# A change to a kernel

A Trainium2 kernel in raw Bass. Each change is traced through the code before it is run; then its result is given, and at the end why.

## The inputs

From the reference program:

~~~python
kernel_name = 'mk_conv_preact_d2_conv_nchw1024_r2_9e8e17'
~~~

The reference program's inputs, by name, type and shape:

~~~text
x: float32 [16, 512, 32, 32]
L0_conv_W: float32 [8, 64, 576]
L0_conv_b: float32 [8, 64]
L1_conv_conv1_w: float32 [128, 512]
L1_conv_conv1_b: float32 [128]
L1_conv_bn1_g: float32 [128]
L1_conv_bn1_b: float32 [128]
L1_conv_bn1_m: float32 [128]
L1_conv_bn1_v: float32 [128]
L1_conv_off_w: float32 [18, 128, 3, 3]
L1_conv_off_b: float32 [18]
L1_conv_dconv_w: float32 [128, 128, 3, 3]
L1_conv_dconv_b: float32 [128]
L1_conv_bn2_g: float32 [128]
L1_conv_bn2_b: float32 [128]
L1_conv_bn2_m: float32 [128]
L1_conv_bn2_v: float32 [128]
L1_conv_conv2_w: float32 [512, 128]
L1_conv_conv2_b: float32 [512]
L1_conv_bn3_g: float32 [512]
L1_conv_bn3_b: float32 [512]
L1_conv_bn3_m: float32 [512]
L1_conv_bn3_v: float32 [512]
~~~

## The kernel

This version passes the check below. Parts that the changes do not touch are left out, as marked.

~~~python
import concourse.bass as bass
from concourse import mybir
from contextlib import ExitStack
def build_program(nc, x, w_group, b_group, w_in, w_off, b_off, w_def, w_out, bn, eye, fold, blocks, offset_fold,
                  grid, tables, out):
    f32, f16, i32, u32 = mybir.dt.float32, mybir.dt.float16, mybir.dt.int32, mybir.dt.uint32
    ALU = mybir.AluOpType
    ACT = mybir.ActivationFunctionType
    IMAGES, CHANNELS, HEIGHT, WIDTH = 16, 512, 32, 32
    PIX = HEIGHT * WIDTH
    HALF = PIX // 2
    HROWS = HEIGHT // 2
    QUADS = CHANNELS // 128
    GROUPS = 8
    GIN = CHANNELS // GROUPS
    TAPS = 9
    PITCH = WIDTH + 2
    PLANE = PITCH * (HEIGHT + 2)
    TILES = 9
    ROWS = TILES * 128
    HPLANE = PITCH * (HEIGHT + 3)
    NDX = ROWS + PITCH
    CH = 128
    OFFS = 2 * TAPS
    CHUNKS = 2 * TAPS
    SLOTS = CHUNKS
    SHIFT = 7
    RING = 3
    TBUFS = 3
    PER = 4
    ROW = 4 * CH
    COLS = PIX // GIN
    XBUFS = 4
    EPS = 1e-5
    ctx = ExitStack()
    with ctx:
        def sb(name, shape, dt):
            return ctx.enter_context(nc.sbuf_tensor("sb_" + name, shape, dt))
        def sem(name):
            return ctx.enter_context(nc.semaphore(name))
        xs = sb("xs", [128, XBUFS, QUADS, PIX], f32)
        split1 = sb("split1", [128, GROUPS, PLANE], f16)
        wg = sb("wg", [128, GROUPS, TAPS, 2 * GIN], f16)
# ... lines 44 to 53 left out
        w1_norm = sb("w1_norm", [128, QUADS * CH], f32)
        wo = sb("wo", [128, TAPS, 64], f16)
        wd = sb("wd", [128, TAPS * CH], f32)
        w2 = sb("w2", [128, QUADS * 128], f32)
        mid = sb("mid", [128, HALF], f32)
        res = sb("res", [128, QUADS, HALF], f32)
        eye_sb = sb("eye_sb", [128, 128], f32)
        blocks_sb = sb("blocks_sb", [128, 128], f32)
        fold_sb = sb("fold_sb", [128, GIN], f32)
        ofold_sb = sb("ofold_sb", [128, 2 * OFFS], f32)
        grid_sb = sb("grid_sb", [128, 8 * OFFS], f32)
        bias0 = sb("bias0", [128, GROUPS], f32)
        bias_off = sb("bias_off", [128, 1], f32)
        eps_sb = sb("eps_sb", [128, 1], f32)
        bn_sb = sb("bn_sb", [128, 6, 5], f32)
        bn_s = sb("bn_s", [128, 6], f32)
        bn_t = sb("bn_t", [128, 6], f32)
        bn_tmp = sb("bn_tmp", [128, 6], f32)
        raw2 = sb("raw2", [128, 2, 6], f32)
        sums1 = sb("sums1", [128, 2, QUADS], f32)
        mv2 = sb("mv2", [128, QUADS, 2], f32)
        gs1 = sb("gs1", [128, 6, QUADS], f32)
        gs2 = sb("gs2", [128, 6, QUADS], f32)
        h_bias = sb("h_bias", [128, 1], f32)
        pos = sb("pos", [128, 8 * OFFS], f32)
        posi = sb("posi", [128, 8 * OFFS], i32)
        posf = sb("posf", [128, 8 * OFFS], f32)
        posg = sb("posg", [128, 8 * OFFS], f32)
        frac = sb("frac", [128, 2, 8, TAPS, 2], f32)
        ridx = sb("ridx", [128, 2, 8, TAPS], i32)
        dx, dy, dxy = diff[:, 0:NDX], diff[:, NDX:NDX + ROWS], diff[:, NDX + ROWS:NDX + 2 * ROWS]
        offs_sb = w1_norm
        raw_wg = rows[:, :, :].rearrange("p a b -> p (a b)")[:, 0:GROUPS * TAPS * GIN]
        raw_wo = diff[:, 0:TAPS * OFFS]
        banks = [ctx.enter_context(nc.psum_tensor(f"bank{n}", [128, 512], f32)) for n in range(8)]
        pair_ps = banks[0:2]
        shuf_ps = (banks[2], banks[5])
        small_ps = banks[3]
        stat1_ps = small_ps[:, 0:2 * QUADS]
        stat2_ps = small_ps[:, 2 * QUADS:4 * QUADS]
        shift_ps = small_ps[:, 32:33]
        offT_ps = small_ps[:, 64:64 + 8 * OFFS]
        valT_ps = banks[4]
        def_ps = banks[6]
        out_ps = banks[7]
        weights_in = sem("weights_in")
        consts_in = sem("consts_in")
        pool_passed = sem("pool_passed")
        dve_passed = sem("dve_passed")
        zeroed = sem("zeroed")
        w_high = sem("w_high")
        w_rounded = sem("w_rounded")
        w_low = sem("w_low")
        bn_chain = sem("bn_chain")
        bn_sqrt = sem("bn_sqrt")
        x_loaded = [[sem(f"x_loaded{p}{q}") for q in range(QUADS)] for p in (0, 1)]
        sums_done = sem("sums_done")
        mean1_done = sem("mean1_done")
        read1_done = sem("read1_done")
        chain1 = sem("chain1")
# ... lines 114 to 149 left out
        val_done = sem("val_done")
        valT_done = sem("valT_done")
        val_out = sem("val_out")
        def_done = sem("def_done")
        d_out = sem("d_out")
        out_done = sem("out_done")
        relu_done = sem("relu_done")
        sum_done = sem("sum_done")
        stored = [sem(f"stored{n}") for n in range(QUADS)]
        N_CONSTS = 12
        POOL_GROUPS = 5
        def count(per, image, n):
            total = image * per + n
            return max(total, 0) if isinstance(image, int) else total
        def landed(image, c):
            return count(16 * CHUNKS // RING, image, 16 * (c // RING + 1))
        def run(eng, step):
            for t in (-2, -1, 0, 1):
                step(t, t % XBUFS, t >= 1, t >= 0, t >= -1, True)
            with eng.Fori(0, (IMAGES - 4) // XBUFS) as j:
                for k in range(2, 2 + XBUFS):
                    step(XBUFS * j + k, k % XBUFS, True, True, True, True)
            step(IMAGES - 2, (IMAGES - 2) % XBUFS, True, True, True, False)
            step(IMAGES - 1, (IMAGES - 1) % XBUFS, True, True, False, False)
            step(IMAGES, IMAGES % XBUFS, True, False, False, False)
        CONV_FIRST = {3: (3, 1), 4: (4, 0), 5: (4, 1), 6: (5, 0), 7: (5, 1), 8: (6, 1), 9: (7, 0),
                      12: (0, 1), 13: (1, 1)}
        CONV_THEN = {2: (3, 0), 7: (6, 0), 9: (7, 1), 11: (0, 0), 12: (1, 0), 16: (2, 0), 17: (2, 1)}
        NEXT_CONV = 11
        OUT_LATE = (6, 9)
        SHUFFLE = {5: (1, 0), 6: (1, 1), 8: (2, 0), 9: (2, 1), 10: (3, 0), 11: (3, 1), 15: (0, 0), 16: (0, 1)}
        NEXT_SHUFFLE = 12
        STATS = {2: 0, 7: 1, 10: 2, 12: 3}
        PARTS2 = (slice(0, 3), slice(3, 4))
        MEAN2, VAR2, ROOT2, SCALE2 = (11, 13), (11, 13), (11, 13), (12, 14)
        W1 = {13: (0, 1, 2), 14: (3,)}
        IN_CONV = {14: (0, 1), 15: (2, 3)}
        SHIFT_SLOT = 15
        H_SLOT = 16
        OFFSET = {17: 0, 0: 1, 1: 2, 2: 3}
        TABLE = {0: (1, 3), 1: (1, 3), 2: (0, 1, 3), 3: (1, 3)}
        TRANSPOSE_OFFSETS, COORDINATES = 3, 4
        SUMS = {0: 0, 2: 1, 4: 2, 5: 3}
        MEAN1, VAR1, ROOT1, SCALE1 = 6, 8, 8, 9
        APPLY = {9: 0, 11: 1, 13: 2, 15: 3}
        def tile_at(s, place):
            if place not in TABLE.get(s, ()):
                return None
            return sum(len(TABLE[r]) for r in TABLE if r < s) + TABLE[s].index(place)
        def plane(ap, row, col, nrows):
            v = ap[:, row * PITCH:(row + nrows) * PITCH]
            return v.rearrange("p (r c) -> p r c", c=PITCH)[:, :, col:col + WIDTH]
        def chunk_at(s, lag, t, tail, b):
            v = s - SHIFT - lag
            if v >= 0:
                return (t, 0, v) if b else (None, 0, 0)
            return (t - 1, 1, v + CHUNKS) if tail and v + CHUNKS >= 0 else (None, 0, 0)
        def outputs_at(s, lag, t, tail, b):
            for q in range(QUADS):
                image, back, c = chunk_at(s, lag + q, t, tail, b)
                if image is not None and c % TAPS == TAPS - 1:
                    yield image, back, c // TAPS, q
        block = ctx.enter_context(nc.Block())
        @block.sync
        def _(sp):
            def load_constants():
                sp.wait_ge(zeroed, 1)
                for dst, src in ((blocks_sb[:, :], blocks), (bias0[0:64, :], b_group), (bn_sb[:, :, :], bn),
                                 (fold_sb[:, :], fold), (w1[:, :], w_in), (bias_off[0:OFFS, :], b_off),
                                 (bias_off[64:64 + OFFS, :], b_off), (eye_sb[:, :], eye),
                                 (ofold_sb[:, :], offset_fold), (grid_sb[:, :], grid), (wd[:, :], w_def),
                                 (w2[:, :], w_out)):
                    sp.dma_start(dst, src).then_inc(consts_in, 16)
            def step(t, u, tail, b, a2, a1):
                new = t + 2
                if a1:
                    sp.wait_ge(sum_done, count(2 * QUADS, t - 2, 2 * QUADS))
                    sp.wait_ge(sums_done, count(2 * QUADS, t, 2 * QUADS))
                    for q in range(QUADS):
                        sp.dma_start(xs[:, (u + 2) % XBUFS, q, :], x[bass.ds(new, 1), q].rearrange("a p n -> (a p) n"))\
                          .then_inc(x_loaded[u % 2][q], 16)
                if not a2:
                    if a1:
                        load_constants()
                for s in range(SLOTS):
                    for m in [tile_at(s, place) for place in TABLE.get(s, ())] if b else ():
                        sp.wait_ge(tile_out, count(TILES, t, m + 1))
                        sp.dma_start(tables[u % 2][m * 128:(m + 1) * 128, :], table_sb[:, m % TBUFS, :])\
                          .then_inc(tile_stored[m % TBUFS], 16)
                    for image, _, half, q in outputs_at(s, 5, t, tail, b):
                        sp.wait_ge(sum_done, count(2 * QUADS, image, half * QUADS + q + 1))
                        dst = out[bass.ds(image, 1), q].rearrange("a p n -> (a p) n")
                        sp.dma_start(dst[:, half * HALF:(half + 1) * HALF], res[:, q, :]).then_inc(stored[q], 16)
            run(sp, step)
            for q in range(QUADS):
                sp.wait_ge(stored[q], 16 * IMAGES * 2)
        @block.gpsimd
        def _(pool):
            def step(t, u, tail, b, a2, a1):
                if not b:
                    return
                pool.wait_ge(pos_done, count(1, t, 1))
                for n in range(TBUFS):
                    pool.wait_ge(tile_stored[n], count(16 * TILES // TBUFS, t, 16 * TILES // TBUFS))
                for c in range(CHUNKS):
                    half, k = divmod(c, TAPS)
                    pool.wait_ge(val_done, count(CHUNKS, t, c - RING + 1))
                    pool.sem_inc(pool_passed, 1)
                    for i in range(PER):
                        pool.indirect_dma_start(
                            out=rows[:, (c % RING) * PER + i, :], out_offset=None, in_=tables[u % 2],
                            in_offset=bass.IndirectOffsetOnAxis(
                                ap=ridx[:, u % 2, half * PER + i, k:k + 1].bitcast(u32), axis=0),
                        ).then_inc(gathered[c % RING][i], 16)
            pool.wait_ge(weights_in, 3 * 16)
            for g in range(POOL_GROUPS, GROUPS):
                nc.gpsimd.tensor_copy(wg[:, g, :, 0:GIN], raw_wg[:, g * TAPS * GIN:(g + 1) * TAPS * GIN]
                                      .rearrange("p (k o) -> p k o", o=GIN)).then_inc(w_high, 1)
            run(pool, step)
        @block.scalar
        def _(act):
            for dst, src in ((raw_wg[0:64, :], w_group), (raw_wg[64:128, :], w_group), (raw_wo, w_off)):
                act.dma_start(dst, src).then_inc(weights_in, 16)
            def batch_norms():
                act.wait_ge(consts_in, 16 * N_CONSTS)
                act.wait_ge(zeroed, 2)
                nc.scalar.activation(bn_tmp[:, :], bn_sb[:, :, 3], ACT.Sqrt, bias=eps_sb[:, 0:1]).then_inc(bn_sqrt, 1)
                act.wait_ge(bn_chain, 4)
            def value_out(image, c):
                act.wait_ge(valT_done, count(CHUNKS, image, c + 1))
                act.wait_ge(def_done, count(CHUNKS, image, c - 1))
                nc.scalar.activation(valT[:, c % 2, :], valT_ps[:, :], ACT.Copy).then_inc(val_out, 1)
            def deform_out(image, half):
                act.wait_ge(def_done, count(CHUNKS, image, TAPS * (half + 1)))
                act.wait_ge(out_done, count(2 * QUADS, image, half * QUADS))
                nc.scalar.activation(mid[:, :], def_ps[:, :], ACT.Identity, bias=bn_t[:, 1:2],
                                     scale=bn_s[:, 1:2]).then_inc(d_out, 1)
            def relu_out(image, half, q):
                act.wait_ge(out_done, count(2 * QUADS, image, half * QUADS + q + 1))
                act.wait_ge(stored[q], count(32, image, 16 * half))
                nc.scalar.activation(res[:, q, :], out_ps[:, :], ACT.Relu, bias=bn_t[:, 2 + q:3 + q],
                                     scale=bn_s[:, 2 + q:3 + q]).then_inc(relu_done, 1)
            def conv_to_sbuf(image, g, half):
                act.wait_ge(conv_done, count(2 * GROUPS, image, 2 * g + half + 1))
                act.wait_ge(shuf_done, count(2 * QUADS, image, 2 * ((g - 3) // 2) + 2 if g >= 3 else 0))
                nc.scalar.activation(conv_sb[:, g % 3, half * HALF:(half + 1) * HALF], pair_ps[half][:, :],
                                     ACT.Identity, bias=bias0[:, g:g + 1]).then_inc(conv_out, 1)
            def step(t, u, tail, b, a2, a1):
                nxt, new = t + 1, t + 2
                un = (u + 2) % XBUFS
                def sum1(q, n):
                    act.wait_ge(x_loaded[u % 2][q], (new - u % 2) * 8 + 16)
                    if q == n == 0:
                        act.wait_ge(low1_done, count(2 * QUADS, new, 0))
                        act.wait_ge(mean1_done, count(1, new, 0))
                    act.wait_ge(sums_done, count(2 * QUADS, new, 2 * q + n))
                    nc.scalar.activation(norm1[:, :], xs[:, un, q, :], (ACT.Identity, ACT.Square)[n],
                                         accum_out=sums1[:, n, q:q + 1]).then_inc(sums_done, 1)
                def apply1(q):
                    act.wait_ge(scale1_done, count(1, new, 1))
                    act.wait_ge(low1_done, count(2 * QUADS, new, 2 * q))
                    nc.scalar.activation(norm1[:, :], xs[:, un, q, :], ACT.Identity, bias=gs1[:, 4, q:q + 1],
                                         scale=gs1[:, 3, q:q + 1]).then_inc(norm1_done, 1)
                def high1(q, e):
                    act.wait_ge(conv_done, count(2 * GROUPS, nxt, 4 * q + 4))
                    p = slice(64 * e, 64 * e + 64)
                    nc.scalar.activation(
                        plane(split1[p, 2 * q + e, :], 1, 1, HEIGHT),
                        xs[p, un, q, :].rearrange("p (r c) -> p r c", c=WIDTH), ACT.Identity,
                        bias=gs1[p, 4, q:q + 1], scale=gs1[p, 3, q:q + 1]).then_inc(norm1_done, 1)
                def root2(part):
                    quads = PARTS2[part]
                    act.wait_ge(var2_done, count(2, nxt, part + 1))
                    nc.scalar.activation(gs2[:, 2, quads], gs2[:, 1, quads], ACT.Sqrt, bias=eps_sb[:, 0:1])\
                      .then_inc(root2_done, 1)
                def scale_w1(q):
                    act.wait_ge(scale2_done, count(2, nxt, 1 + q // 3))
                    act.wait_ge(in_done, count(2, nxt, 0))
                    act.wait_ge(offT_done, count(1, t, 1))
                    w = slice(q * CH, (q + 1) * CH)
                    nc.scalar.activation(w1_norm[:, w], w1[:, w], ACT.Identity, scale=gs2[:, 3, q:q + 1])\
                      .then_inc(w1_done, 1)
                def h_out():
# ... lines 333 to 336 left out
                    for half in (0, 1):
                        act.wait_ge(in_done, count(2, nxt, half + 1))
                        nc.scalar.activation(
                            plane(h_sb[:, :], 1 + half * HROWS, 1, HROWS),
                            pair_ps[half][:, :].rearrange("p (r c) -> p r c", c=WIDTH), ACT.Relu,
                            bias=h_bias[:, 0:1], scale=bn_s[:, 0:1]).then_inc(h_done, 1)
                    act.wait_ge(h_done, count(2, nxt, 2))
                    act.wait_ge(off_done, count(1, nxt, 0))
                    nc.scalar.activation(h_split[:, 0, :], h_sb[:, :], ACT.Copy).then_inc(h_high, 1)
                def tile_to_sbuf(m):
                    act.wait_ge(tile_done, count(TILES, t, m + 1))
                    act.wait_ge(tile_stored[m % TBUFS], count(16 * TILES // TBUFS, t, 16 * (m // TBUFS)))
                    nc.scalar.activation(table_sb[:, m % TBUFS, :], shuf_ps[m % 2][:, :], ACT.Copy).then_inc(tile_out, 1)
                def offsets_out():
                    act.wait_ge(off_done, count(1, t, 1))
                    act.wait_ge(in_done, count(2, t, 2))
                    nc.scalar.activation(offs_sb[:, :], small_ps[:, :], ACT.Identity, bias=bias_off[:, 0:1])\
                      .then_inc(off_out, 1)
                for s in range(SLOTS):
                    if s == 0 and a2:
                        conv_to_sbuf(nxt, *CONV_THEN[SLOTS - 1])
                    if s - 1 in CONV_THEN and (a1 if s > NEXT_CONV else a2):
                        conv_to_sbuf(new if s > NEXT_CONV else nxt, *CONV_THEN[s - 1])
                    if a2 and s == H_SLOT:
                        h_out()
                    image, _, c = chunk_at(s, 3, t, tail, b)
                    if image is not None and c % TAPS == TAPS - 1:
                        deform_out(image, c // TAPS)
                    if a1 and not a2 and s == MEAN1:
                        batch_norms()
                    if b and s == TRANSPOSE_OFFSETS:
                        offsets_out()
                    if a1 and s == ROOT1:
                        act.wait_ge(var1_done, count(1, new, 1))
                        nc.scalar.activation(gs1[:, 2, :], gs1[:, 1, :], ACT.Sqrt, bias=eps_sb[:, 0:1])\
                          .then_inc(root1_done, 1)
                    if b and tile_at(s, 0) is not None:
                        tile_to_sbuf(tile_at(s, 0))
                    if a1 and s in SUMS:
                        sum1(SUMS[s], 0)
                    if s in CONV_FIRST and s not in OUT_LATE and (a1 if s >= NEXT_CONV else a2):
                        conv_to_sbuf(new if s >= NEXT_CONV else nxt, *CONV_FIRST[s])
                    image, _, c = chunk_at(s, 1, t, tail, b)
                    if image is not None:
# ... lines 381 to 389 left out
                    if a1 and s in APPLY:
                        apply1(APPLY[s])
                        high1(APPLY[s], 0)
                    if s in OUT_LATE and a2:
                        conv_to_sbuf(nxt, *CONV_FIRST[s])
                    if a1 and s in SUMS:
                        sum1(SUMS[s], 1)
                    if a1 and s in APPLY:
                        high1(APPLY[s], 1)
                    if b and tile_at(s, 3) is not None:
                        tile_to_sbuf(tile_at(s, 3))
            run(act, step)
        @block.vector
        def _(dve):
            nc.vector.memset(bias0[:, :], 0.0)
            nc.vector.memset(bias_off[:, :], 0.0).then_inc(zeroed, 1)
            nc.vector.memset(split1[:, :, :].rearrange("p a b -> p (a b)").bitcast(f32), 0.0)
            nc.vector.memset(wo[:, :, :].rearrange("p a b -> p (a b)").bitcast(f32), 0.0)
            nc.vector.memset(h_sb[:, :], 0.0)
            nc.vector.memset(eps_sb[:, :], EPS).then_inc(zeroed, 1)
            dve.wait_ge(weights_in, 3 * 16)
            for g in range(POOL_GROUPS):
                nc.vector.tensor_copy(wg[:, g, :, 0:GIN], raw_wg[:, g * TAPS * GIN:(g + 1) * TAPS * GIN]
                                      .rearrange("p (k o) -> p k o", o=GIN))
            dve.wait_ge(zeroed, 2)
            nc.vector.tensor_copy(wo[:, :, 0:OFFS], raw_wo.rearrange("p (k o) -> p k o", o=OFFS))\
              .then_inc(w_rounded, 1)
            dve.wait_ge(w_rounded, 1)
            for g in range(GROUPS):
                if g >= POOL_GROUPS:
                    dve.wait_ge(w_high, g - POOL_GROUPS + 1)
                nc.vector.tensor_tensor(wg[:, g, :, GIN:2 * GIN], raw_wg[:, g * TAPS * GIN:(g + 1) * TAPS * GIN]
                                        .rearrange("p (k o) -> p k o", o=GIN), wg[:, g, :, 0:GIN], ALU.subtract)
            nc.vector.tensor_tensor(wo[:, :, OFFS:2 * OFFS], raw_wo.rearrange("p (k o) -> p k o", o=OFFS),
                                    wo[:, :, 0:OFFS], ALU.subtract).then_inc(w_low, 1)
            dve.wait_ge(bn_sqrt, 1)
            nc.vector.reciprocal(bn_t[:, :], bn_tmp[:, :]).then_inc(bn_chain, 1)
            dve.wait_ge(bn_chain, 1)
            nc.vector.tensor_tensor(bn_s[:, :], bn_t[:, :], bn_sb[:, :, 0], ALU.mult)
            nc.vector.tensor_tensor(bn_tmp[:, :], bn_sb[:, :, 4], bn_sb[:, :, 2], ALU.subtract).then_inc(bn_chain, 1)
            dve.wait_ge(bn_chain, 2)
            nc.vector.tensor_tensor(bn_t[:, :], bn_tmp[:, :], bn_s[:, :], ALU.mult).then_inc(bn_chain, 1)
            dve.wait_ge(bn_chain, 3)
            nc.vector.tensor_tensor(bn_t[:, :], bn_t[:, :], bn_sb[:, :, 1], ALU.add).then_inc(bn_chain, 1)
            def step(t, u, tail, b, a2, a1):
                nxt, new = t + 1, t + 2
                def interpolate(image, parity, c):
                    half, k = divmod(c, TAPS)
                    first = (c % RING) * PER
                    for i in range(PER):
                        dve.wait_ge(gathered[c % RING][i], landed(image, c))
                        r = rows[:, first + i, :]
                        op = nc.vector.scalar_tensor_tensor(
                            r[:, 0:2 * CH], r[:, 2 * CH:4 * CH], frac[:, parity, half * PER + i, k, 0:1],
                            r[:, 0:2 * CH], ALU.mult, ALU.add)
                    op.then_inc(lerp_y, 1)
                    dve.wait_ge(valT_done, count(CHUNKS, image, c - 1))
                    dve.wait_ge(lerp_y, count(CHUNKS, image, c + 1))
                    for i in range(PER):
                        r = rows[:, first + i, :]
                        op = nc.vector.scalar_tensor_tensor(
                            val[:, c % 2, i * CH:(i + 1) * CH], r[:, CH:2 * CH],
                            frac[:, parity, half * PER + i, k, 1:2], r[:, 0:CH], ALU.mult, ALU.add)
                    op.then_inc(val_done, 1)
                def add_residual(image, buf, half, q):
                    dve.wait_ge(relu_done, count(2 * QUADS, image, half * QUADS + q + 1))
                    nc.vector.tensor_tensor(res[:, q, :], res[:, q, :],
                                            xs[:, buf, q, half * HALF:(half + 1) * HALF], ALU.add)\
                      .then_inc(sum_done, 1)
                def variance1():
                    dve.wait_ge(mean1_done, count(1, new, 1))
                    nc.vector.tensor_scalar(gs1[:, 0:2, :].rearrange("p a b -> p (a b)"), stat1_ps, 1.0 / PIX, None,
                                            ALU.mult).then_inc(read1_done, 1)
                    dve.wait_ge(read1_done, count(1, new, 1))
                    nc.vector.tensor_tensor(gs1[:, 5, :], gs1[:, 0, :], gs1[:, 0, :], ALU.mult).then_inc(chain1, 1)
                    dve.wait_ge(chain1, count(2, new, 1))
                    nc.vector.tensor_tensor(gs1[:, 1, :], gs1[:, 1, :], gs1[:, 5, :], ALU.subtract)\
                      .then_inc(var1_done, 1)
                def scale1():
                    dve.wait_ge(root1_done, count(1, new, 1))
                    nc.vector.reciprocal(gs1[:, 3, :], gs1[:, 2, :]).then_inc(chain1, 1)
                    dve.wait_ge(chain1, count(2, new, 2))
                    nc.vector.scalar_tensor_tensor(gs1[:, 4, :], gs1[:, 0, :], -1.0, gs1[:, 3, :], ALU.mult,
                                                   ALU.mult).then_inc(scale1_done, 1)
                def low1(q):
                    for e in (0, 1):
                        p, o = slice(64 * e, 64 * e + 64), slice(64 - 64 * e, 128 - 64 * e)
                        dve.wait_ge(norm1_done, count(3 * QUADS, new, 3 * q + e + 2))
                        nc.vector.tensor_tensor(
                            plane(split1[o, 2 * q + e, :], 1, 1, HEIGHT),
                            norm1[p, :].rearrange("p (r c) -> p r c", c=WIDTH),
                            plane(split1[p, 2 * q + e, :], 1, 1, HEIGHT), ALU.subtract).then_inc(low1_done, 1)
                def add_shuffled(image, buf, q, half):
                    dve.wait_ge(shuf_done, count(2 * QUADS, image, 2 * q + half + 1))
                    h = slice(half * HALF, (half + 1) * HALF)
                    nc.vector.tensor_tensor(xs[:, buf, q, h], shuf_ps[half][:, :], xs[:, buf, q, h], ALU.add)\
                      .then_inc(mid_done, 1)
                def statistics2(q):
                    dve.wait_ge(mid_done, count(2 * QUADS, nxt, 2 * q + 2))
                    for a in (0, 1):
                        op = nc.vector.bn_stats(raw2[:, a, :], xs[:, (u + 1) % XBUFS, q, a * HALF:(a + 1) * HALF])
                    op.then_inc(agg2_chain, 1)
                    dve.wait_ge(agg2_chain, count(2 * QUADS, nxt, 2 * q + 1))
                    dve.wait_ge(mean2_done, count(2, nxt, 0))
                    dve.sem_inc(dve_passed, 1)
                    nc.vector.bn_aggr(mv2[:, q, :], raw2[:, :, :]).then_inc(agg2_chain, 1)
                    dve.wait_ge(agg2_chain, count(2 * QUADS, nxt, 2 * q + 2))
                    nc.vector.scalar_tensor_tensor(mv2[:, q, 1:2], mv2[:, q, 0:1], mv2[:, q, 0:1], mv2[:, q, 1:2],
                                                   ALU.mult, ALU.add).then_inc(stats2_done, 1)
                def variance2(part):
                    quads = PARTS2[part]
                    dve.wait_ge(mean2_done, count(2, nxt, part + 1))
                    nc.vector.tensor_copy(gs2[:, 0:2, quads], stat2_ps.rearrange("p (q m) -> p m q", m=2)[:, :, quads])\
                      .then_inc(read2_done, 1)
                    dve.wait_ge(read2_done, count(2, nxt, part + 1))
                    nc.vector.tensor_tensor(gs2[:, 5, quads], gs2[:, 0, quads], gs2[:, 0, quads], ALU.mult)\
                      .then_inc(square2, 1)
                    dve.wait_ge(square2, count(2, nxt, part + 1))
                    nc.vector.tensor_tensor(gs2[:, 1, quads], gs2[:, 1, quads], gs2[:, 5, quads], ALU.subtract)\
                      .then_inc(var2_done, 1)
                def scale2(part):
                    quads = PARTS2[part]
                    dve.wait_ge(root2_done, count(2, nxt, part + 1))
                    nc.vector.reciprocal(gs2[:, 3, quads], gs2[:, 2, quads]).then_inc(recip2, 1)
                    dve.wait_ge(recip2, count(2, nxt, part + 1))
                    nc.vector.scalar_tensor_tensor(gs2[:, 4, quads], gs2[:, 0, quads], -1.0, gs2[:, 3, quads],
                                                   ALU.mult, ALU.mult).then_inc(scale2_done, 1)
                def bias_of_h():
                    dve.wait_ge(shift_done, count(1, nxt, 1))
                    nc.vector.tensor_scalar(h_bias[:, :], shift_ps, bn_s[:, 0:1], bn_t[:, 0:1], ALU.mult, ALU.add)\
                      .then_inc(bias_done, 1)
# ... lines 521 to 533 left out
                def coordinates():
                    dve.wait_ge(offT_done, count(1, t, 1))
                    nc.vector.tensor_tensor(pos[:, :], offT_ps[:, :], grid_sb[:, :], ALU.add).then_inc(pos_chain, 1)
                    dve.wait_ge(pos_chain, count(8, t, 1))
                    nc.vector.tensor_scalar(pos[:, :], pos[:, :], -1.0, float(HEIGHT), ALU.max, ALU.min)\
                      .then_inc(pos_chain, 1)
                    dve.wait_ge(pos_chain, count(8, t, 2))
                    nc.vector.tensor_copy(posi[:, :], pos[:, :]).then_inc(pos_chain, 1)
                    dve.wait_ge(pos_chain, count(8, t, 3))
                    nc.vector.tensor_copy(posf[:, :], posi[:, :]).then_inc(pos_chain, 1)
                    dve.wait_ge(pos_chain, count(8, t, 4))
                    nc.vector.tensor_tensor(posg[:, :], posf[:, :], pos[:, :], ALU.is_gt).then_inc(pos_chain, 1)
                    dve.wait_ge(pos_chain, count(8, t, 5))
                    nc.vector.tensor_tensor(posf[:, :], posf[:, :], posg[:, :], ALU.subtract).then_inc(pos_chain, 1)
                    dve.wait_ge(pos_chain, count(8, t, 6))
                    nc.vector.tensor_scalar(posf[:, :], posf[:, :], float(HEIGHT - 1), None, ALU.min)\
                      .then_inc(pos_chain, 1)
                    dve.wait_ge(pos_chain, count(8, t, 7))
                    yx = posf[:, :].rearrange("p (a b c) -> p a b c", b=TAPS, c=2)
                    row = posg[:, 0:8 * TAPS].rearrange("p (a b) -> p a b", b=TAPS)
                    nc.vector.scalar_tensor_tensor(row, yx[:, :, :, 0], float(PITCH), yx[:, :, :, 1], ALU.mult,
                                                   ALU.add).then_inc(pos_chain, 1)
                    dve.wait_ge(pos_chain, count(8, t, 8))
                    nc.vector.tensor_scalar(ridx[:, u % 2, :, :], row, float(PITCH + 1), None, ALU.add)
                    nc.vector.tensor_tensor(frac[:, u % 2, :, :, :].rearrange("p a b c -> p (a b c)"), pos[:, :],
                                            posf[:, :], ALU.subtract).then_inc(pos_done, 1)
                for s in range(SLOTS):
                    if a1 and s == VAR1:
# ... lines 562 to 571 left out
                    image, back, c = chunk_at(s, 0, t, tail, b)
                    if image is not None:
                        interpolate(image, (u - back) % 2, c)
                    if a2 and s in STATS:
                        statistics2(STATS[s])
                    if a2 and s in VAR2:
                        variance2(VAR2.index(s))
                    if a2 and s in SCALE2:
                        scale2(SCALE2.index(s))
                    for image, back, half, q in outputs_at(s, 5, t, tail, b):
                        add_residual(image, (u - back) % XBUFS, half, q)
                    if a1 and s - 1 in APPLY:
                        low1(APPLY[s - 1])
                    if b and s == COORDINATES:
                        coordinates()
                    if a2 and s == H_SLOT + 1:
                        differences()
            run(dve, step)
        @block.tensor
        def _(pe):
            pe.wait_ge(consts_in, 16 * N_CONSTS)
            def transpose_values(image, c):
                pe.wait_ge(val_done, count(CHUNKS, image, c + 1))
                pe.wait_ge(val_out, count(CHUNKS, image, c))
                for i in range(PER):
                    op = nc.tensor.transpose(valT_ps[:, i * CH:(i + 1) * CH],
                                             val[:, c % 2, i * CH:(i + 1) * CH], eye_sb[:, :])
                op.then_inc(valT_done, 1)
            def deform(image, c):
                half, k = divmod(c, TAPS)
                pe.wait_ge(val_out, count(CHUNKS, image, c + 1))
                if k == 0:
                    pe.wait_ge(d_out, count(2, image, half))
                nc.tensor.matmul(def_ps[:, :], wd[:, k * CH:(k + 1) * CH], valT[:, c % 2, :], start=k == 0,
                                 stop=k == TAPS - 1).then_inc(def_done, 1)
            def out_conv(image, half, q):
                if q == 0:
                    pe.wait_ge(d_out, count(2, image, half + 1))
                pe.wait_ge(relu_done, count(2 * QUADS, image, half * QUADS + q))
                nc.tensor.matmul(out_ps[:, :], w2[:, q * 128:(q + 1) * 128], mid[:, :], start=True, stop=True)\
                  .then_inc(out_done, 1)
            def group_conv(image, g, half):
                pe.wait_ge(w_low, 1)
                pe.wait_ge(low1_done, count(2 * QUADS, image, g + 1))
                pe.wait_ge(conv_out, count(2 * GROUPS, image, 2 * g + half - 1))
                if g == 2:
                    pe.wait_ge(h_done, count(2, image - 1, half + 1))
                for k in range(TAPS):
                    ky, kx = divmod(k, 3)
                    op = nc.tensor.matmul(pair_ps[half][:, :], wg[:, g, k, :],
                                          plane(split1[:, g, :], ky + half * HROWS, kx, HROWS),
                                          start=k == 0, stop=k == TAPS - 1)
                op.then_inc(conv_done, 1)
            def shuffle(image, q, half):
                pe.wait_ge(conv_out, count(2 * GROUPS, image, 4 * q + 4))
                pe.wait_ge(mid_done, count(2 * QUADS, image, 2 * q + half - 1))
                if q == 1 and half == 0:
                    pe.wait_ge(tile_out, count(TILES, image - 1, TILES))
                for jj in range(COLS // 2):
                    for e in (0, 1):
                        j = half * (COLS // 2) + jj
                        op = nc.tensor.matmul(
                            shuf_ps[half][64 * e:64 * e + 64, jj * GIN:(jj + 1) * GIN],
                            conv_sb[:, (2 * q + e) % 3, j:j + COLS * (GIN - 1) + 1:COLS], fold_sb[:, :],
                            start=True, stop=True)
                op.then_inc(shuf_done, 1)
            def offset_conv(image, quarter, third):
                part = quarter // 2
                if quarter == third == 0:
                    pe.wait_ge(bias_done, count(1, image, 1))
                    pe.wait_ge(h_high, count(1, image, 1))
                if quarter == 2 and third == 0:
                    pe.wait_ge(h_low, count(1, image, 1))
                for k in (range(5), range(5, TAPS))[quarter % 2][2 * third:2 * third + 2]:
                    ky, kx = divmod(k, 3)
                    for half in (0, 1):
                        op = nc.tensor.matmul(small_ps[64 * half:64 * half + 64, :], wo[:, k, :],
                                              plane(h_split[:, part, :], ky + half * HROWS, kx, HROWS),
                                              start=part == k == 0, stop=part == 1 and k == TAPS - 1)
                    if part == 1 and k == TAPS - 1:
                        op.then_inc(off_done, 1)
            def step(t, u, tail, b, a2, a1):
                nxt, new = t + 1, t + 2
                def mean1():
                    pe.wait_ge(sums_done, count(2 * QUADS, new, 2 * QUADS))
                    pe.wait_ge(pos_done, count(1, t, 1))
                    nc.tensor.matmul(stat1_ps, blocks_sb[:, :], sums1[:, :, :].rearrange("p a b -> p (a b)"),
                                     start=True, stop=True).then_inc(mean1_done, 1)
# ... lines 660 to 671 left out
                def in_conv(q):
                    pe.wait_ge(w1_done, count(QUADS, nxt, q + 1))
                    for half in (0, 1):
                        if q == 0 and a1:
                            pe.wait_ge(conv_out, count(2 * GROUPS, new, 3 + half))
                        elif q == 0:
                            pe.wait_ge(conv_out, count(2 * GROUPS, nxt, 2 * GROUPS - 1 + half))
                        op = nc.tensor.matmul(pair_ps[half][:, :], w1_norm[:, q * CH:(q + 1) * CH],
                                              xs[:, (u + 1) % XBUFS, q, half * HALF:(half + 1) * HALF],
# ... lines 681 to 683 left out
                def shift_product():
                    pe.wait_ge(scale2_done, count(2, nxt, 2))
                    for q in range(QUADS):
                        op = nc.tensor.matmul(shift_ps, w1[:, q * CH:(q + 1) * CH], gs2[:, 4, q:q + 1], start=q == 0,
                                              stop=q == QUADS - 1)
                    op.then_inc(shift_done, 1)
                def table_tile(m):
                    if m < 2:
                        pe.wait_ge(mid_done, count(2 * QUADS, nxt, m + 1) if a2 else count(2 * QUADS, t, 2 * QUADS))
                        pe.wait_ge(diff_done, count(3, t, 3))
                    else:
                        pe.wait_ge(tile_out, count(TILES, t, m - 1))
                    r = slice(m * 128, (m + 1) * 128)
                    for i, src in enumerate((h_sb[:, r], dx[:, r], dy[:, r], dxy[:, r])):
                        op = nc.tensor.transpose(shuf_ps[m % 2][:, i * CH:(i + 1) * CH], src, eye_sb[:, :])
                    op.then_inc(tile_done, 1)
                def transpose_offsets():
                    pe.wait_ge(off_out, count(1, t, 1))
                    by_block = offT_ps.rearrange("p (h i c) -> p i h c", h=2, i=PER)
                    for i in range(PER):
                        op = nc.tensor.matmul(by_block[:, i], offs_sb[:, i * 128:(i + 1) * 128], ofold_sb[:, :],
                                              start=True, stop=True)
                    op.then_inc(offT_done, 1)
                def offsets_and_table(s, place):
                    image = nxt if s == SLOTS - 1 else t
                    if s in OFFSET and (a2 if s == SLOTS - 1 else b) and place < 3:
                        offset_conv(image, OFFSET[s], place)
                    if b and tile_at(s, place) is not None:
                        table_tile(tile_at(s, place))
                for s in range(SLOTS):
                    conv_of = (new if s >= NEXT_CONV else nxt) if (a1 if s >= NEXT_CONV else a2) else None
                    if a2 and s in MEAN2:
                        mean2(MEAN2.index(s))
                    if s < SLOTS - 1:
                        offsets_and_table(s, 0)
                    if conv_of is not None and s in CONV_FIRST:
                        group_conv(conv_of, *CONV_FIRST[s])
                    image, _, c = chunk_at(s, 1, t, tail, b)
                    if image is not None:
                        transpose_values(image, c)
                    if a1 and s == MEAN1:
                        mean1()
                    if a2 and s == SHIFT_SLOT:
                        shift_product()
                    if s < SLOTS - 1:
                        offsets_and_table(s, 1)
                    for q in IN_CONV.get(s, ()) if a2 else ():
                        in_conv(q)
                    if s in SHUFFLE and (a1 if s >= NEXT_SHUFFLE else a2):
                        shuffle(new if s >= NEXT_SHUFFLE else nxt, *SHUFFLE[s])
                    if conv_of is not None and s in CONV_THEN:
                        group_conv(conv_of, *CONV_THEN[s])
                    if s == SLOTS - 1:
                        offsets_and_table(s, 0)
                        offsets_and_table(s, 1)
# ... lines 739 to 752 left out
    blocks = np.kron(np.eye(8, dtype=np.float32), np.full((16, 16), 1 / 16, np.float32))
# ... lines 754 to 765 left out
def kernel(x, L0_conv_W, L0_conv_b, L1_conv_conv1_w, L1_conv_conv1_b, L1_conv_bn1_g, L1_conv_bn1_b, L1_conv_bn1_m,
# ... lines 767 to 772 left out
    def wide(*vectors):
        return np.stack([np.asarray(v).reshape(-1, 128).T for v in vectors], axis=-1)
    eye, fold, blocks, offset_fold, grid = constants()
    bn = np.concatenate([
        wide(L1_conv_bn1_g, L1_conv_bn1_b, L1_conv_bn1_m, L1_conv_bn1_v, L1_conv_conv1_b),
        wide(L1_conv_bn2_g, L1_conv_bn2_b, L1_conv_bn2_m, L1_conv_bn2_v, L1_conv_dconv_b),
        wide(L1_conv_bn3_g, L1_conv_bn3_b, L1_conv_bn3_m, L1_conv_bn3_v, L1_conv_conv2_b)], axis=1)
# ... lines 780 to 792 left out
    args = [nc.dram_tensor(name, a.shape, mybir.dt.from_np(a.dtype), kind="ExternalInput").ap()
            for name, a in arrays.items()]
    tables = [nc.dram_tensor(f"table{n}", (9 * 128, 512), mybir.dt.float32, kind="Internal").ap() for n in (0, 1)]
    out = nc.dram_tensor("out", (16, 4, 128, 1024), mybir.dt.float32, kind="ExternalOutput").ap()
# ... lines 797 to 800 left out
~~~

## The check

Each version is built for the chip and then run in the instruction-level simulator with its race detector on. The run must end, and the outputs must be finite and agree with the reference within bounds. A version can fail by a data race, a semaphore race, a deadlock, NaN or inf, wrong values, a read of memory that it has not written, or a refusal by the build. The simulator fills memory that was never written with NaN and refuses most reads of bytes that still belong to an earlier tile. The race detector takes semaphore waits and drains, with what follows from them, as order. Queue order serves between TensorE's matmuls and transposes, except in the row-tile case below; on another engine it does not order a compute instruction's write after an earlier compute instruction's read, whatever the distance. It also counts as data races, when nothing orders them, two engines on one PSUM bank and 32-partition quadrant, reads included; two matmuls from different row tiles of one tiling mode into one bank and quadrant; and two Pool instructions in which different Q7 cores both read or both write the same 16 partitions, the cores being counted from each operand's start partition. A wait on an engine's compute instruction covers its earlier compute instructions. Most reads of SBUF or PSUM bytes last written under another tensor's name are refused, padding included.

## Change 1, to the kernel above

~~~diff
--- before.py
+++ after.py
@@ -65,6 +65,7 @@
         bias0 = sb("bias0", [128, GROUPS], f32)
         bias_off = sb("bias_off", [128, 1], f32)
         eps_sb = sb("eps_sb", [128, 1], f32)
+        warm = sb("warm", [128, 1], f32)
         bn_sb = sb("bn_sb", [128, 6, 5], f32)
         bn_s = sb("bn_s", [128, 6], f32)
         bn_t = sb("bn_t", [128, 6], f32)
@@ -96,11 +97,14 @@
         valT_ps = banks[4]
         def_ps = banks[6]
         out_ps = banks[7]
-        weights_in = sem("weights_in")
+        blocks_in = sem("blocks_in")
+        wg_in = [sem(f"wg_in{q}") for q in range(QUADS)]
+        wo_in = sem("wo_in")
         consts_in = sem("consts_in")
         pool_passed = sem("pool_passed")
         dve_passed = sem("dve_passed")
         zeroed = sem("zeroed")
+        table_loaded = sem("table_loaded")
         w_high = sem("w_high")
         w_rounded = sem("w_rounded")
         w_low = sem("w_low")
@@ -156,8 +160,8 @@
         relu_done = sem("relu_done")
         sum_done = sem("sum_done")
         stored = [sem(f"stored{n}") for n in range(QUADS)]
-        N_CONSTS = 12
-        POOL_GROUPS = 5
+        N_CONSTS = 11
+        POOL_GROUPS = 4
         def count(per, image, n):
             total = image * per + n
             return max(total, 0) if isinstance(image, int) else total
@@ -176,9 +180,12 @@
                       12: (0, 1), 13: (1, 1)}
         CONV_THEN = {2: (3, 0), 7: (6, 0), 9: (7, 1), 11: (0, 0), 12: (1, 0), 16: (2, 0), 17: (2, 1)}
         NEXT_CONV = 11
+        BATCH_NORMS = 10
+        WEIGHTS = {10: 1, 12: 2, 14: 3}
         OUT_LATE = (6, 9)
         SHUFFLE = {5: (1, 0), 6: (1, 1), 8: (2, 0), 9: (2, 1), 10: (3, 0), 11: (3, 1), 15: (0, 0), 16: (0, 1)}
         NEXT_SHUFFLE = 12
+        FIRST_SHUFFLE = 15
         STATS = {2: 0, 7: 1, 10: 2, 12: 3}
         PARTS2 = (slice(0, 3), slice(3, 4))
         MEAN2, VAR2, ROOT2, SCALE2 = (11, 13), (11, 13), (11, 13), (12, 14)
@@ -212,14 +219,21 @@
         block = ctx.enter_context(nc.Block())
         @block.sync
         def _(sp):
+            def load_weights():
+                sp.dma_start(blocks_sb[:, :], blocks).then_inc(blocks_in, 16)
+                for q in range(QUADS):
+                    cols = slice(2 * q * TAPS * GIN, (2 * q + 2) * TAPS * GIN)
+                    for rows_of in (slice(0, 64), slice(64, 128)):
+                        sp.dma_start(raw_wg[rows_of, cols], w_group[:, cols]).then_inc(wg_in[q], 16)
             def load_constants():
                 sp.wait_ge(zeroed, 1)
-                for dst, src in ((blocks_sb[:, :], blocks), (bias0[0:64, :], b_group), (bn_sb[:, :, :], bn),
+                for dst, src in ((bias0[0:64, :], b_group), (bn_sb[:, :, :], bn),
                                  (fold_sb[:, :], fold), (w1[:, :], w_in), (bias_off[0:OFFS, :], b_off),
                                  (bias_off[64:64 + OFFS, :], b_off), (eye_sb[:, :], eye),
                                  (ofold_sb[:, :], offset_fold), (grid_sb[:, :], grid), (wd[:, :], w_def),
                                  (w2[:, :], w_out)):
                     sp.dma_start(dst, src).then_inc(consts_in, 16)
+                sp.dma_start(raw_wo, w_off).then_inc(wo_in, 16)
             def step(t, u, tail, b, a2, a1):
                 new = t + 2
                 if a1:
@@ -230,6 +244,7 @@
                           .then_inc(x_loaded[u % 2][q], 16)
                 if not a2:
                     if a1:
+                        load_weights()
                         load_constants()
                 for s in range(SLOTS):
                     for m in [tile_at(s, place) for place in TABLE.get(s, ())] if b else ():
@@ -261,20 +276,18 @@
                             in_offset=bass.IndirectOffsetOnAxis(
                                 ap=ridx[:, u % 2, half * PER + i, k:k + 1].bitcast(u32), axis=0),
                         ).then_inc(gathered[c % RING][i], 16)
-            pool.wait_ge(weights_in, 3 * 16)
             for g in range(POOL_GROUPS, GROUPS):
+                pool.wait_ge(wg_in[g // 2], 2 * 16)
                 nc.gpsimd.tensor_copy(wg[:, g, :, 0:GIN], raw_wg[:, g * TAPS * GIN:(g + 1) * TAPS * GIN]
                                       .rearrange("p (k o) -> p k o", o=GIN)).then_inc(w_high, 1)
             run(pool, step)
         @block.scalar
         def _(act):
-            for dst, src in ((raw_wg[0:64, :], w_group), (raw_wg[64:128, :], w_group), (raw_wo, w_off)):
-                act.dma_start(dst, src).then_inc(weights_in, 16)
+            act.wait_ge(zeroed, 1)
+            nc.scalar.activation(warm[:, 0:1], bias_off[:, 0:1], ACT.Sqrt).then_inc(table_loaded, 1)
             def batch_norms():
                 act.wait_ge(consts_in, 16 * N_CONSTS)
-                act.wait_ge(zeroed, 2)
                 nc.scalar.activation(bn_tmp[:, :], bn_sb[:, :, 3], ACT.Sqrt, bias=eps_sb[:, 0:1]).then_inc(bn_sqrt, 1)
-                act.wait_ge(bn_chain, 4)
             def value_out(image, c):
                 act.wait_ge(valT_done, count(CHUNKS, image, c + 1))
                 act.wait_ge(def_done, count(CHUNKS, image, c - 1))
@@ -363,7 +376,11 @@
                     if image is not None and c % TAPS == TAPS - 1:
                         deform_out(image, c // TAPS)
                     if a1 and not a2 and s == MEAN1:
+                        act.wait_ge(zeroed, 2)
+                    if a1 and not a2 and s == BATCH_NORMS:
                         batch_norms()
+                    if a1 and not a2 and s == SLOTS - 1:
+                        act.wait_ge(bn_chain, 4)
                     if b and s == TRANSPOSE_OFFSETS:
                         offsets_out()
                     if a1 and s == ROOT1:
@@ -407,30 +424,42 @@
             nc.vector.memset(wo[:, :, :].rearrange("p a b -> p (a b)").bitcast(f32), 0.0)
             nc.vector.memset(h_sb[:, :], 0.0)
             nc.vector.memset(eps_sb[:, :], EPS).then_inc(zeroed, 1)
-            dve.wait_ge(weights_in, 3 * 16)
-            for g in range(POOL_GROUPS):
-                nc.vector.tensor_copy(wg[:, g, :, 0:GIN], raw_wg[:, g * TAPS * GIN:(g + 1) * TAPS * GIN]
-                                      .rearrange("p (k o) -> p k o", o=GIN))
+            def weights(q):
+                dve.wait_ge(wg_in[q], 2 * 16)
+                groups = (2 * q, 2 * q + 1)
+                if groups[0] < POOL_GROUPS:
+                    for g in groups:
+                        op = nc.vector.tensor_copy(wg[:, g, :, 0:GIN], raw_wg[:, g * TAPS * GIN:(g + 1) * TAPS * GIN]
+                                                   .rearrange("p (k o) -> p k o", o=GIN))
+                    op.then_inc(w_rounded, 1)
+                    dve.wait_ge(w_rounded, q + 1)
+                else:
+                    dve.wait_ge(w_high, groups[1] - POOL_GROUPS + 1)
+                for g in groups:
+                    op = nc.vector.tensor_tensor(
+                        wg[:, g, :, GIN:2 * GIN], raw_wg[:, g * TAPS * GIN:(g + 1) * TAPS * GIN]
+                        .rearrange("p (k o) -> p k o", o=GIN), wg[:, g, :, 0:GIN], ALU.subtract)
+                op.then_inc(w_low, 1)
+            def offset_weights():
+                dve.wait_ge(wo_in, 16)
+                nc.vector.tensor_copy(wo[:, :, 0:OFFS], raw_wo.rearrange("p (k o) -> p k o", o=OFFS))\
+                  .then_inc(w_rounded, 1)
+                dve.wait_ge(w_rounded, POOL_GROUPS // 2 + 1)
+                nc.vector.tensor_tensor(wo[:, :, OFFS:2 * OFFS], raw_wo.rearrange("p (k o) -> p k o", o=OFFS),
+                                        wo[:, :, 0:OFFS], ALU.subtract).then_inc(w_low, 1)
+            def batch_norms():
+                dve.wait_ge(bn_sqrt, 1)
+                nc.vector.reciprocal(bn_t[:, :], bn_tmp[:, :]).then_inc(bn_chain, 1)
+                dve.wait_ge(bn_chain, 1)
+                nc.vector.tensor_tensor(bn_s[:, :], bn_t[:, :], bn_sb[:, :, 0], ALU.mult)
+                nc.vector.tensor_tensor(bn_tmp[:, :], bn_sb[:, :, 4], bn_sb[:, :, 2], ALU.subtract)\
+                  .then_inc(bn_chain, 1)
+                dve.wait_ge(bn_chain, 2)
+                nc.vector.tensor_tensor(bn_t[:, :], bn_tmp[:, :], bn_s[:, :], ALU.mult).then_inc(bn_chain, 1)
+                dve.wait_ge(bn_chain, 3)
+                nc.vector.tensor_tensor(bn_t[:, :], bn_t[:, :], bn_sb[:, :, 1], ALU.add).then_inc(bn_chain, 1)
             dve.wait_ge(zeroed, 2)
-            nc.vector.tensor_copy(wo[:, :, 0:OFFS], raw_wo.rearrange("p (k o) -> p k o", o=OFFS))\
-              .then_inc(w_rounded, 1)
-            dve.wait_ge(w_rounded, 1)
-            for g in range(GROUPS):
-                if g >= POOL_GROUPS:
-                    dve.wait_ge(w_high, g - POOL_GROUPS + 1)
-                nc.vector.tensor_tensor(wg[:, g, :, GIN:2 * GIN], raw_wg[:, g * TAPS * GIN:(g + 1) * TAPS * GIN]
-                                        .rearrange("p (k o) -> p k o", o=GIN), wg[:, g, :, 0:GIN], ALU.subtract)
-            nc.vector.tensor_tensor(wo[:, :, OFFS:2 * OFFS], raw_wo.rearrange("p (k o) -> p k o", o=OFFS),
-                                    wo[:, :, 0:OFFS], ALU.subtract).then_inc(w_low, 1)
-            dve.wait_ge(bn_sqrt, 1)
-            nc.vector.reciprocal(bn_t[:, :], bn_tmp[:, :]).then_inc(bn_chain, 1)
-            dve.wait_ge(bn_chain, 1)
-            nc.vector.tensor_tensor(bn_s[:, :], bn_t[:, :], bn_sb[:, :, 0], ALU.mult)
-            nc.vector.tensor_tensor(bn_tmp[:, :], bn_sb[:, :, 4], bn_sb[:, :, 2], ALU.subtract).then_inc(bn_chain, 1)
-            dve.wait_ge(bn_chain, 2)
-            nc.vector.tensor_tensor(bn_t[:, :], bn_tmp[:, :], bn_s[:, :], ALU.mult).then_inc(bn_chain, 1)
-            dve.wait_ge(bn_chain, 3)
-            nc.vector.tensor_tensor(bn_t[:, :], bn_t[:, :], bn_sb[:, :, 1], ALU.add).then_inc(bn_chain, 1)
+            weights(0)
             def step(t, u, tail, b, a2, a1):
                 nxt, new = t + 1, t + 2
                 def interpolate(image, parity, c):
@@ -582,6 +611,11 @@
                         add_residual(image, (u - back) % XBUFS, half, q)
                     if a1 and s - 1 in APPLY:
                         low1(APPLY[s - 1])
+                    if a1 and not a2 and s in WEIGHTS:
+                        weights(WEIGHTS[s])
+                    if a1 and not a2 and s == SLOTS - 1:
+                        offset_weights()
+                        batch_norms()
                     if b and s == COORDINATES:
                         coordinates()
                     if a2 and s == H_SLOT + 1:
@@ -589,7 +623,7 @@
             run(dve, step)
         @block.tensor
         def _(pe):
-            pe.wait_ge(consts_in, 16 * N_CONSTS)
+            pe.wait_ge(blocks_in, 16)
             def transpose_values(image, c):
                 pe.wait_ge(val_done, count(CHUNKS, image, c + 1))
                 pe.wait_ge(val_out, count(CHUNKS, image, c))
@@ -611,7 +645,7 @@
                 nc.tensor.matmul(out_ps[:, :], w2[:, q * 128:(q + 1) * 128], mid[:, :], start=True, stop=True)\
                   .then_inc(out_done, 1)
             def group_conv(image, g, half):
-                pe.wait_ge(w_low, 1)
+                pe.wait_ge(w_low, g // 2 + 1)
                 pe.wait_ge(low1_done, count(2 * QUADS, image, g + 1))
                 pe.wait_ge(conv_out, count(2 * GROUPS, image, 2 * g + half - 1))
                 if g == 2:
@@ -638,6 +672,7 @@
             def offset_conv(image, quarter, third):
                 part = quarter // 2
                 if quarter == third == 0:
+                    pe.wait_ge(w_low, QUADS + 1)
                     pe.wait_ge(bias_done, count(1, image, 1))
                     pe.wait_ge(h_high, count(1, image, 1))
                 if quarter == 2 and third == 0:
@@ -723,6 +758,8 @@
                         transpose_values(image, c)
                     if a1 and s == MEAN1:
                         mean1()
+                    if a1 and not a2 and s == FIRST_SHUFFLE:
+                        pe.wait_ge(consts_in, 16 * N_CONSTS)
                     if a2 and s == SHIFT_SLOT:
                         shift_product()
                     if s < SLOTS - 1:
~~~

### Trace

**Step 1. The diff, hunk by hunk.**
- SBUF gains `warm`, [128, 1] f32.
- `weights_in` goes. `blocks_in`, `wg_in[0..3]`, `wo_in` and `table_loaded` come.
- `N_CONSTS` becomes 11 and `POOL_GROUPS` becomes 4.
- `BATCH_NORMS`, `WEIGHTS` and `FIRST_SHUFFLE` name slots.
- SP: `load_weights` loads `blocks_sb` and `raw_wg` by column quarter. `load_constants` loses `blocks` and gains `raw_wo` on `wo_in`.
- Pool: one `wg_in[g // 2]` wait per group.
- ACT: its three DMAs go, and a `warm` activation reading `bias_off` comes. `zeroed` 2 stays at slot 6, `batch_norms` moves to slot 10 and `bn_chain` 4 to slot 17, all in the first trip.
- DVE: the weight and batch-norm preamble becomes functions. `weights(0)` stays before the run, and the rest is in slots 10, 12, 14 and 17.
- PE: the first wait is `blocks_in`. `w_low` is waited per quad, then 5 in `offset_conv`. `consts_in` is waited at slot 15.

**Step 2. Which trip do the new guards select?** `run` calls t=-2 with tail, b and a2 false and a1 true. t=-1 already has a2 true. So `a1 and not a2` holds for t=-2 alone, once per engine.

**Step 3. Constant counts.** The `load_constants` list holds bias0, bn, fold, w1, bias_off twice, eye, ofold, grid, wd and w2. That is 11, matching `16 * N_CONSTS` = 176. `raw_wo` is counted on `wo_in`, waited at 16. Each `wg_in[q]` receives two DMAs, 32, which DVE waits for in full, and for q=2 and q=3 Pool too. The columns of q are [1152q, 1152q+1152), and group g reads [576g, 576g+576), so quarter g//2 covers it on both partition halves.

**Step 4. Rounding and low-part counters.** `weights(0)` raises `w_rounded` to 1 and waits for 1. `weights(1)` does so with 2, and `offset_weights` raises it to 3 and waits for 4//2+1 = 3. For q=2 the wait is `w_high` >= 2, and for q=3 it is 4; Pool increments four times, for groups 4 to 7. `w_low` becomes 1, 2, 3, 4, then 5. PE asks g//2+1: group 0 at slot 11 needs 1, groups 2 and 3 need 2 (`weights(1)`, slot 10), group 7 needs 4 (slot 14). `offset_conv` asks 5, first in slot 17 of t=-1. The counters agree.

**Step 5. Does PE read a constant before `consts_in`?** In t=-2 PE runs `mean1` at slot 6, reading `blocks_sb` (covered by `blocks_in`) and `sums1`. Slots 11 to 13 run group convolutions over `wg` and `split1`. The first `shuffle` reads `fold_sb` at slot 15, and the new wait stands earlier in that slot. Reads of `eye_sb`, `wd`, `w2`, `w1` and `ofold_sb` come in later trips. Closed.

**Step 6. Does ACT read unready data after its waits moved?** Slots 0 to 5 run sums over `xs`, needing only `x_loaded`. `ROOT1` at slot 8 reads `eps_sb`, with `zeroed` 2 waited at slot 6. `high1` at slot 9 writes `split1` after its memset, by the same wait. The first `conv_to_sbuf` in t=-2 is at slot 12 and reads `bias0`; `batch_norms` waited for 176 at slot 10. `bn_s` and `bn_t` are read in later trips, after `bn_chain` 4 at slot 17. Closed.

**Step 7. DVE and the reused buffers.** `offset_weights` reads `raw_wo`, which aliases `diff`. The later `bn_chain` increments follow its subtract, and DVE itself waits for `bn_chain` 3, so those reads are covered before `differences()` in t=-1. `raw_wg` aliases `rows`. The first gathers wait for `pos_done` of image 0, a DVE increment long after `weights(3)`. Pool's copies of groups 4 to 7 are covered by the `w_high` waits in DVE. `bn_sb` is read on DVE after `bn_sqrt`, whose ACT instruction followed the `consts_in` wait. Closed.

**Step 8. Can slots 10 to 17 lock up?** DVE at slot 10 waits for DMAs that SP issues with no wait beyond `zeroed` >= 1. At slot 17 DVE waits for `bn_sqrt`, issued by ACT at slot 10 after the constants and its waits of earlier slots. ACT at slot 17 waits for `bn_chain` 4, after its slot-17 `conv_to_sbuf`, which needs PE's slot-16 convolution, `w_low` 2 and `low1` of group 2. None of those needs ACT past slot 17. No cycle is visible; some DVE slot lines are left out.

**Step 9. The new `warm` activation.** ACT runs `act.wait_ge(zeroed, 1)` and then `nc.scalar.activation(warm[:, 0:1], bias_off[:, 0:1], ACT.Sqrt).then_inc(table_loaded, 1)`. The bytes were written by `memset(bias_off[:, :], 0.0).then_inc(zeroed, 1)`, so the read is of written memory and the root of 0 is finite. The operands are SBUF fp32 and legal.

Who writes `bias_off` next? SP's `load_constants` does `sp.wait_ge(zeroed, 1)` and then DMAs `b_off` into `bias_off[0:OFFS, :]` and `bias_off[64:64 + OFFS, :]`, partitions 0-17 and 64-81. Both are inside ACT's 128-partition read.

**Step 10. Is that read ordered with those writes?** SP's earlier waits in t=-2 are `sum_done` with count 8·(-4)+8, clamped to 0, and `sums_done` with 8·(-2)+8, clamped to 0. Neither brings anything from ACT. The remaining wait is `zeroed` 1, a DVE increment that releases SP and ACT alike. `table_loaded` is the only semaphore that reports the `warm` read, and it is a new name which no added line waits for; unchanged lines cannot name it. In the other direction, ACT waits for `consts_in` only at slot 10, after the read, which orders nothing here.

Could SP's preceding DMAs create the order? They delay issue, but the Trainium skill gives a DMA's completion semaphore as the order available, and no wait holds SP back for ACT. The earlier code had no such pair: its first ACT use of `bias_off`, in `offsets_out`, came after the constants wait. So the write after the read is unordered on every schedule.

**Step 11. Remaining places.** The `warm` output has no reader and no other writer. The semaphore count rises by six net; the printed lines do not show the total. `wo` is zeroed before `wait_ge(zeroed, 2)` on DVE, and its rounding comes later. No second fault is visible.

**Step 12. Weighing.** The counters, constants and trip guards hold. The one fault is ACT's read of `bias_off` against SP's two DMAs into it, both released by `zeroed` >= 1 with `table_loaded` never waited for. A race detector that takes semaphore order should report it at the start of the run, though the values would probably come out right. The forecast is a data race.

Verdict before the run: it fails with a data race (chance of passing: 5 in 100).

### Result

The version failed with a data race.

~~~text
RaceCondition: Single-core race (core 0)
WRITE(sb_bias_off) without proper synchronization with prior op READ(sb_bias_off) which is Activation instruction #1, but this WRITE is only synchronized with Activation instructions through #0. The current op is SDMA packets on HWDGE queue of SP (qSPDynamicHW) engines 0,1,2,3,4,5,6,7,8 (#17 on engine 0).
Prior Instruction I-2997 : ACT Activation wait:S[zeroed]>=1 out=[dt.float32@sb_warm_set:[[1, 128], [1, 1]]] in=[dt.float32@sb_bias_off_set:[[1, 128], [1, 1]], 0, 1, 0] func=ActivationFunctionType.Sqrt  update:S[table_loaded]++1
Current Instruction I-72 :  SP DMACopy out=[dt.float32@sb_bias_off_set:[[1, 18], [1, 1]]] in=[dt.float32@b_off_set:[[1, 18], [1, 1]]] queue=qSPDynamicHW mode=Copy oob_is_err=True cce_op=AluOpType.bypass single_packet=False ant_dge_precooked=True  update:S[consts_in]+=16
~~~

## Trying a fix

Steps 9 and 10 found it: I-2997 is the `warm` activation's read, and I-72 is SP's 18-partition DMA into `bias_off`. The second such DMA has the same slip. A repair must give `warm` an input that no DMA overwrites; `warm` itself, zeroed first, spares SP another wait.

~~~diff
--- before.py
+++ after.py
@@ -285,5 +285,5 @@
         def _(act):
             act.wait_ge(zeroed, 1)
-            nc.scalar.activation(warm[:, 0:1], bias_off[:, 0:1], ACT.Sqrt).then_inc(table_loaded, 1)
+            nc.scalar.activation(warm[:, 0:1], warm[:, 0:1], ACT.Sqrt).then_inc(table_loaded, 1)
             def batch_norms():
                 act.wait_ge(consts_in, 16 * N_CONSTS)
@@ -419,4 +419,5 @@
         @block.vector
         def _(dve):
+            nc.vector.memset(warm[:, :], 0.0)
             nc.vector.memset(bias0[:, :], 0.0)
             nc.vector.memset(bias_off[:, :], 0.0).then_inc(zeroed, 1)
~~~

ACT no longer reads `bias_off` before the constants land, so both DMAs lose the conflicting read. The `warm` memset precedes the one that raises `zeroed` to 1, so ACT's wait covers it, and nothing else touches `warm`. No count or allocation changes. The remaining risk is a second fault hidden by this early stop, most likely among the moved waits that touch left-out lines; the printed counts and orders all hold. Chance of passing: 88 in 100.

The patched version passed the check.

The pass confirms that the reported pair is gone and that no second fault appears; the patched version was not run on a chip. It cures the fault with one more memset and no new wait: the early Sqrt and the load order stay. "A repair must give `warm` an input" is too strong: a wait on `table_loaded` in `load_constants` would also order the pair. No other printed place needs mending.

## Why change 1 failed

The rule is the check's: semaphore waits give order, and a release shared by reader and writer orders neither before the other. Before the change ACT first read `bias_off` in `offsets_out`, behind its wait for the constants.

The unordered access is real on a chip too, but its only product is `warm`, which nothing reads; the DMAs write the same bytes either way, so no output could change.

The trace in hindsight. Steps 9 and 10 decided it: the overlap, then the clamped SP waits and the unwaited `table_loaded`. Step 10 is too narrow in calling `table_loaded` the only semaphore that reports the read: a wait on a later ACT instruction would cover it too, but SP makes none before these DMAs. The counts of steps 3, 4 and 11 hold when recounted: 11 constants, 32 per `wg_in[q]`, `w_rounded` 3, `w_low` 5, and six more semaphores net. Step 8 left some DVE slot lines open. The patched version keeps the slot moves and the new counters, so its pass settles the doubts of steps 3 to 8 for the simulator.

To carry over. When a warm-up instruction borrows an existing tile as its input, check that each later writer of that tile is ordered after the warm-up: by a wait on it, by a wait on a later compute instruction of its engine, or through a chain of waits and drains. This holds even if the result is thrown away.
